# A change to a kernel

A Trainium2 kernel in Tile for eight cores. Each change is traced through the code before it is run; then its result is given, and at the end why.

## The inputs

From the reference program:

~~~python
kernel_name = 'mk_prb_d1_jaxref_r8_00d929'
~~~

The reference program's inputs, by name, type and shape, before any split over the cores:

~~~text
L0_attn_x: bfloat16 [32, 256, 128]
L0_attn_Wq: bfloat16 [128, 128]
L0_attn_bq: bfloat16 [128]
L0_attn_Wk: bfloat16 [128, 128]
L0_attn_bk: bfloat16 [128]
L0_attn_Wv: bfloat16 [128, 128]
L0_attn_bv: bfloat16 [128]
L0_attn_Wm: bfloat16 [128, 128]
L0_attn_bm: bfloat16 [128]
L0_ffn_w_ln1: bfloat16 [128]
L0_ffn_Wq: bfloat16 [128, 1024]
L0_ffn_Wkva: bfloat16 [128, 48]
L0_ffn_Wkvb: bfloat16 [16, 512]
L0_ffn_Wo: bfloat16 [1024, 128]
L0_ffn_w_ln2: bfloat16 [128]
L0_ffn_Wgate: bfloat16 [128, 8]
L0_ffn_expert_bias: bfloat16 [8]
L0_ffn_Wg: bfloat16 [8, 128, 64]
L0_ffn_Wu: bfloat16 [8, 128, 64]
L0_ffn_Wd: bfloat16 [8, 64, 128]
L0_ffn_sWg: bfloat16 [1, 128, 64]
L0_ffn_sWu: bfloat16 [1, 128, 64]
L0_ffn_sWd: bfloat16 [1, 64, 128]
~~~

## The kernel

This version passes the check below. Parts that the changes do not touch are left out, as marked.

~~~python
import numpy as np
from concourse import mybir, bass
from concourse import libnrt
F32 = mybir.dt.float32
BF = mybir.dt.bfloat16
FH = mybir.dt.float16
AL = mybir.AluOpType
AF = mybir.ActivationFunctionType
AX = mybir.AxisListType
PE, ACT, POOL, DVE, SP = (mybir.EngineType.PE, mybir.EngineType.Activation, mybir.EngineType.Pool,
                          mybir.EngineType.DVE, mybir.EngineType.SP)
NB = 4
EPS = 1e-5
ORDER = [(k, b) for b in range(4) for k in "MA"]
def input_shard_spec():
    return {"L0_attn_x": (("core_a", "core_b", "hbm"), None, None)}
def _consts():
    t = np.arange(256.0)
    f = 1.0 / 100000.0 ** (np.arange(0, 32, 2) / 32.0)
    ang = np.outer(np.repeat(f, 2), t)
    c, s = np.cos(ang), np.sin(ang)
    s[0::2] *= -1.0
    ident = np.eye(128)
    tq = np.concatenate([c, s, c, s], 0)
    tk = np.concatenate([np.tile(c, (4, 1)), np.tile(s, (4, 1))], 1)
    p = np.arange(128)
    hm = (p[:, None] // 8 == np.arange(16)[None, :]).astype(float)
    neg = np.where(np.arange(16)[None, None, :] > p[:, None, None], -60000.0, 0.0)
    neg = np.broadcast_to(neg, (128, 16, 16)).reshape(128, 256)
    tri = np.where(p[:, None] > p[None, :], -60000.0, 0.0)
    bd = np.zeros((128, 4, 8))
    for g in range(4):
        for q in range(128):
            bd[q, g, (4 * g + q // 32) % 8] = 1.0
    c0 = np.concatenate([ident, bd.reshape(128, 32)], 1).astype(np.float16)
    c1 = np.concatenate([tk, tq], 1).astype(np.float16)
    c2 = np.concatenate([hm, neg, tri], 1).astype(np.float16)
    return c0, c1, c2
def kernel(tc, ins, outs):
    nc = tc.nc
    I = {k[3:]: v for k, v in ins.items()}
# ... lines 42 to 47 left out
    kd = nc.dram_tensor("kd", [128, 1024], FH)
    md = nc.dram_tensor("md", [NB, 32, 128], FH)
    cd = nc.dram_tensor("cd", [NB, 8, 256], FH)
    from contextlib import ExitStack
    with ExitStack() as st:
# ... lines 53 to 55 left out
        pp = st.enter_context(tc.sbuf_pool(name="pp", bufs=5))
        psS = st.enter_context(tc.psum_pool(name="psS", bufs=2))
        psV = st.enter_context(tc.psum_pool(name="psV", bufs=2))
        psM = st.enter_context(tc.psum_pool(name="psM", bufs=2))
        def misc():
            return psM.tile([128, 512], F32, tag="m", name="m")
        fl = lambda ap: ap.rearrange("p a b -> p (a b)")
        def load(name, shape, ap, eng, dt=BF):
            t = cp.tile(shape, dt, name=name)
            eng.dma_start(out=t[:], in_=ap)
            return t
        x = cp.tile([128, 8, 128], BF, name="x")
# ... lines 68 to 71 left out
        wq = load("wq", [128, 16, 64], I["ffn_Wq"].rearrange("c (h d) -> c h d", h=16), nc.scalar)
        c1 = load("c1", [128, c1_np.shape[1]], c1_d[:, :], nc.scalar, FH)
        wkva = load("wkva", [128, 48], I["ffn_Wkva"][:, :], nc.sync)
        w1 = load("w1", [128, 1], I["ffn_w_ln1"].rearrange("(p o) -> p o", o=1), nc.sync)
        wkvb = load("wkvb", [16, 512], I["ffn_Wkvb"][:, :], nc.sync)
        for b in range(1, NB):
# ... lines 78 to 80 left out
        awv = load("awv", [128, 128], I["attn_Wv"][:, :], nc.sync)
        abq = load("abq", [128, 1], I["attn_bq"].rearrange("(p o) -> p o", o=1), nc.sync)
        abk = load("abk", [128, 1], I["attn_bk"].rearrange("(p o) -> p o", o=1), nc.sync)
        abv = load("abv", [1, 128], I["attn_bv"].rearrange("(o p) -> o p", o=1), nc.sync)
        c2 = load("c2", [128, c2_np.shape[1]], c2_d[:, :], nc.sync, FH)
        wo = cp.tile([128, 4, 128], BF, name="wo")
        for j in range(4):
            nc.sync.dma_start(out=wo[32 * j:32 * j + 32, :, :],
                              in_=I["ffn_Wo"].rearrange("(g j x) c -> j x g c", j=4, x=64)[j, 0:32])
        w2 = load("w2", [128, 1], I["ffn_w_ln2"].rearrange("(p o) -> p o", o=1), nc.sync)
        wgate = load("wgate", [128, 8], I["ffn_Wgate"][:, :], nc.sync)
        ebias = load("ebias", [1, 8], I["ffn_expert_bias"].rearrange("(o p) -> o p", o=1), nc.sync)
        wg = load("wg", [128, 8, 64], I["ffn_Wg"].rearrange("e c i -> c e i"), nc.sync)
        wu = load("wu", [128, 8, 64], I["ffn_Wu"].rearrange("e c i -> c e i"), nc.sync)
        swg = load("swg", [128, 64], I["ffn_sWg"][0], nc.sync)
        swu = load("swu", [128, 64], I["ffn_sWu"][0], nc.sync)
        wd = load("wd", [128, 4, 128], I["ffn_Wd"].rearrange("(r s) i c -> (s i) r c", s=2), nc.sync)
        swd = load("swd", [64, 128], I["ffn_sWd"][0], nc.sync)
        awm = load("awm", [128, 128], I["attn_Wm"][:, :], nc.sync)
        abm = load("abm", [1, 128], I["attn_bm"].rearrange("(o p) -> o p", o=1), nc.sync)
        ident = c0[:, 0:128]
        bd = c0[:, 128:160].rearrange("p (g i) -> p g i", g=4)
        tk = c1[:, 0:512]
        tq = c1[:, 512:768]
        hm = c2[:, 0:16]
        neg = c2[:, 16:272]
        tri = c2[:, 272:400]
        ones1 = cp.tile([1, 128], BF, name="ones1")
        mhalf = cp.tile([128, 16], F32, name="mhalf")
        VL = cp.tile([128, 8, 17], FH, name="VL")
        WLm = cp.tile([128, 4, 2, 4, 16], BF, name="WLm")
        junk = cp.tile([128, 512], BF, name="junk")
        QS = cp.tile([128, 4, 1024], FH, name="QS")
        KS = cp.tile([128, 4, 1024], FH, name="KS")
        V1 = cp.tile([128, 8, 16, 9], FH, name="V1")
        QR = cp.tile([128, 8, 1024], FH, name="QR")
        QL = cp.tile([128, 2, 1024], FH, name="QL")
        KR = cp.tile([128, 1024], FH, name="KR")
        KL = cp.tile([128, 4, 1024], FH, name="KL")
        QP = cp.tile([128, 1024], FH, name="QP")
        KP = cp.tile([128, 1024], FH, name="KP")
        xn = cp.tile([128, 8, 128], FH, name="xn")
        hn = cp.tile([128, 8, 128], FH, name="hn")
        xnT = cp.tile([128, 8, 128], FH, name="xnT")
        hT = cp.tile([128, 8, 128], FH, name="hT")
        zT = cp.tile([128, 8, 128], FH, name="zT")
        x2 = cp.tile([128, 8, 128], F32, name="x2")
        acc = cp.tile([128, 8, 128], FH, name="acc")
        fin = cp.tile([128, 8, 128], BF, name="fin")
        land = cp.tile([128, 8, 8, 128], BF, name="land")
        R = cp.tile([128, 2, 8, 16], F32, name="R")
        w1f = cp.tile([128, 1], F32, name="w1f")
        w2f = cp.tile([128, 1], F32, name="w2f")
        abqf = cp.tile([128, 1], F32, name="abqf")
        abkf = cp.tile([128, 1], F32, name="abkf")
        mvs = cp.tile([128, 8, 2], F32, name="mvs")
        rr_ = cp.tile([128, 8, 2], F32, name="rr_")
# ... lines 138 to 155 stand in the diff
        wqn = cp.tile([128, 16, 32], BF, name="wqn")
        WR = cp.tile([128, 8, 2, 2, 32], BF, name="WR")
        WKa = cp.tile([128, 4, 32], BF, name="WKa")
        WKb = cp.tile([128, 4, 32], BF, name="WKb")
        WQL = cp.tile([128, 2, 2, 64], FH, name="WQL")
# ... lines 161 to 271 stand in the diff
                for s in range(2):
                    rp = slice(64 * s, 64 * s + 64)
                    nc.tensor.matmul(S[:, s, oc], KL[rp, v, kc], QL[rp, i, qc], start=False, stop=False)
            tri_mask(S)
            return S
        def qk_A(b, p):
            S = psS.tile([128, 2, 512], F32, tag="s", name="s")
            g, jj = p // 2, 2 * (p % 2)
            for kb in range(2):
                kc = slice(256 * b + 128 * kb, 256 * b + 128 * kb + 128)
                qc = slice(256 * b + 128 * kb, 256 * b + 256)
                oc = slice(256 * kb, 256 + 128 * kb)
                for s in range(2):
                    rp = slice(32 * (jj + s), 32 * (jj + s) + 9)
# ... lines 286 to 365 stand in the diff
            lgv = mg[:, 0:16].rearrange("p (t e) -> p t e", t=2)
            sel = wk.tile([128, 2, 8], F32, name="sel")
# ... lines 368 to 429 stand in the diff
                for pr in range(4):
                    nc.tensor.matmul(oo, H[:, pr, 128 * t:128 * t + 128], wdf[:, pr, :], start=(pr == 0), stop=False)
                nc.tensor.matmul(oo, H[0:64, 4, 128 * t:128 * t + 128], wdh[:], start=False, stop=False)
# ... lines 433 to 440 stand in the diff
                me = int(arm) % 128
                at = lambda k: libnrt.logical_to_physical_core_id(arm.logical - r + k, arm.node_id_4)
                if r:
                    if b < NB:
                        sl = slice(2 * b, 2 * b + 2)
                        dst = libnrt.PhysicalAddress.from_phys(at(0), node_id=arm.node_id_4)
                        cc.remote_dma(land[:, r, sl, :], fin[:, sl, :], remote_sem=cc.sems[b], pid=dst.pnc, routing_id=dst.rid,
                                      dma_engine_mask=libnrt.get_dma_mask_from_physical(me, at(0)))
                else:
                    if b == 0:
                        cc.wait_entry_barrier(synchronizes=[])
                    if b < NB:
                        nc.sync.dma_start(out=out[b].rearrange("(t p) c -> p t c", p=128), in_=fin[:, 2 * b:2 * b + 2, :])
                    if b > 0:
                        c = b - 1
                        sl = slice(2 * c, 2 * c + 2)
                        n = sum(bin(libnrt.get_dma_mask_from_physical(at(k), me)).count("1") for k in range(1, 8))
                        cc.wait_inc(cc.sems[c], n, acquire=[land[:, 1:8, sl, :]])
                        for t in range(2):
# ... lines 460 to 472 stand in the diff
            nc.gpsimd.memset(WLm[:], 0.0)
# ... lines 474 to 594 stand in the diff
~~~

## The check

Each version is built for the chip and then run in the instruction-level simulator with its race detector on. The run must end, and the outputs must be finite and agree with the reference within bounds. A version can fail by a data race, a semaphore race, a deadlock, NaN or inf, wrong values, a read of memory that it has not written, or a refusal by the build. The simulator fills memory that was never written with NaN and refuses most reads of bytes that still belong to an earlier tile. Tile gives a tile its slot at its first write; tiles of one tag take their slots in the order in which the code first writes them, while other ready work may be reordered; a deadlock over slots is found when the kernel is built. The race detector takes semaphore waits and drains, with what follows from them, as order. Queue order serves between TensorE's matmuls and transposes, except in the row-tile case below; on another engine it does not order a compute instruction's write after an earlier compute instruction's read, whatever the distance. It also counts as data races, when nothing orders them, two engines on one PSUM bank and 32-partition quadrant, reads included; two matmuls from different row tiles of one tiling mode into one bank and quadrant; and two Pool instructions in which different Q7 cores both read or both write the same 16 partitions, the cores being counted from each operand's start partition. A wait on an engine's compute instruction covers its earlier compute instructions. Most reads of SBUF or PSUM bytes last written under another tensor's name are refused, padding included.

## Change 1, to the kernel above

~~~diff
--- before.py
+++ after.py
@@ -138,18 +138,23 @@
         rr0 = cp.tile([128, 8, 2], F32, name="rr0")
         nm = cp.tile([128, 8, 2], F32, name="nm")
         def stats(t0, t1):
+            n = t1 - t0
             for t in range(t0, t1):
+                yield D(.3)
                 bs = wk.tile([128, 6], F32, name="bs")
                 nc.vector.bn_stats(bs[:], x[:, t, :])
                 nc.vector.bn_aggr(mvs[:, t, :], bs[:])
-            n = t1 - t0
+            yield D(.15)
             nc.vector.tensor_scalar(rr0[:, t0:t1, 0], mvs[:, t0:t1, 1], EPS, None, AL.add)
             nc.vector.tensor_scalar(rr0[:, t0:t1, 1], mvs[:, t0:t1, 1], 1.0 + EPS, EPS * EPS, AL.mult, AL.add)
+            yield G(.34 + .32 * n)
             nc.gpsimd.tensor_tensor(rr_[:, t0:t1, :], rr0[:, t0:t1, :], mhalf[:, 0:2 * n].rearrange("p (a b) -> p a b", b=2), AL.pow)
+            yield D(.08)
             nc.vector.scalar_tensor_tensor(nm[:, t0:t1, :], rr_[:, t0:t1, :], -1.0, mvs[:, t0:t1, 0:1].broadcast_to([128, n, 2]), AL.mult, AL.mult)
         def norm(b, eng):
             for dst, i in ((hn, 1), (xn, 0)):
                 for k in (2 * b, 2 * b + 1):
+                    yield D(.23) if eng is nc.vector else G(.43)
                     eng.tensor_scalar(dst[:, k, :], x[:, k, :], rr_[:, k, i:i + 1], nm[:, k, i:i + 1], AL.mult, AL.add)
         identb = cp.tile([128, 128], BF, name="identb")
         wqT = cp.tile([128, 4, 128], BF, name="wqT")
@@ -161,111 +166,140 @@
         BD = cp.tile([128, 4, 8, 16], BF, name="BD")
         WVO = cp.tile([128, 2, 128], FH, name="WVO")
         def xpose(b):
+            yield P(512, 4, alloc=1)
             mt = misc()
             mh = mt[:].bitcast(FH)
             for t in range(2):
                 nc.tensor.transpose(mh[:, 128 * t:128 * t + 128], hn[:, 2 * b + t, :], ident)
+            for t in range(2):
                 nc.tensor.transpose(mh[:, 256 + 128 * t:256 + 128 * t + 128], xn[:, 2 * b + t, :], ident)
             sl = slice(2 * b, 2 * b + 2)
+            yield D(.26, need=[("f0",)])
             nc.vector.tensor_scalar(fl(hT[:, sl, :]), mh[:, 0:256], w1f[:], None, AL.mult)
+            yield D(.2, free=1, post=("xnT", b))
             nc.vector.tensor_copy(fl(xnT[:, sl, :]), mh[:, 256:512])
-        def mla_proj(b):
-            sl = slice(2 * b, 2 * b + 2)
+        def kproj(b):
             tok = slice(256 * b, 256 * b + 256)
-            h = fl(hT[:, sl, :])
+            h = fl(hT[:, 2 * b:2 * b + 2, :])
+            yield P(512, 2, alloc=1)
             mk = misc()
             nc.tensor.matmul(mk[:, 0:256], fl(WKa[:]), h, start=True, stop=True)
             nc.tensor.matmul(mk[:, 256:512], fl(WKb[:]), h, start=True, stop=True)
+            yield D(.6, free=1)
             tmp = wk.tile([128, 2, 256], F32, name="ktmp")
             nc.vector.tensor_tensor(fl(tmp[:]), mk[:], tk, AL.mult)
+            yield G(.68, post=("KR", b)) if b else D(.34, post=("KR", b))
             (nc.gpsimd if b else nc.vector).tensor_tensor(KR[:, tok], tmp[:, 0, :], tmp[:, 1, :], AL.add)
-            yield
-            yield from rope(b, 0)
-            for v in range(2):
-                ml = misc()
-                for u in range(2):
-                    nc.tensor.matmul(ml[:, 256 * u:256 * u + 256], WLm[:, 2 * v + u].rearrange("p a b c -> p (a b c)"), h, start=True, stop=True)
-                nc.scalar.copy(KL[:, 2 * v:2 * v + 2, tok], ml[:].rearrange("p (i t) -> p i t", i=2))
-                yield
+        def rope(b, rr):
+            tok = slice(256 * b, 256 * b + 256)
+            h = fl(hT[:, 2 * b:2 * b + 2, :])
+            yield P(512, 2, alloc=1)
+            mr = misc()
+            for u in range(2):
+                nc.tensor.matmul(mr[:, 256 * u:256 * u + 256], WR[:, 2 * rr + u].rearrange("p a b c -> p (a b c)"), h, start=True, stop=True)
+            yield D(.6, free=1, post=("QR", b, rr))
+            nc.vector.tensor_tensor(QR[:, 2 * rr:2 * rr + 2, tok], mr[:].rearrange("p (i t) -> p i t", i=2),
+                                    tq.unsqueeze(1).broadcast_to([128, 2, 256]), AL.mult)
+        def klproj(b, v):
+            tok = slice(256 * b, 256 * b + 256)
+            h = fl(hT[:, 2 * b:2 * b + 2, :])
+            yield P(512, 2, alloc=1)
+            ml = misc()
+            for u in range(2):
+                nc.tensor.matmul(ml[:, 256 * u:256 * u + 256], WLm[:, 2 * v + u].rearrange("p a b c -> p (a b c)"), h, start=True, stop=True)
+            yield A_(.48, free=1, post=("KL", b, v))
+            nc.scalar.copy(KL[:, 2 * v:2 * v + 2, tok], ml[:].rearrange("p (i t) -> p i t", i=2))
+        def qlproj(b):
+            tok = slice(256 * b, 256 * b + 256)
+            h = fl(hT[:, 2 * b:2 * b + 2, :])
+            yield P(512, 2, alloc=1)
             mq = misc()
             for i in range(2):
                 nc.tensor.matmul(mq[:, 256 * i:256 * i + 256], fl(WQL[:, i]), h, start=True, stop=True)
+            yield A_(.48, free=1, post=("QL", b))
             nc.scalar.copy(QL[:, :, tok], mq[:].rearrange("p (i t) -> p i t", i=2))
-            yield
+        def vlproj(b):
+            sl = slice(2 * b, 2 * b + 2)
+            yield P(32, 2, alloc=1)
             ml = misc()
             for t in range(2):
                 nc.tensor.matmul(ml[:, 16 * t:16 * t + 16], hT[:, 2 * b + t, :], wkva[:, 0:16], start=True, stop=True)
+            yield D(.1, free=1, post=("VL", b))
             nc.vector.tensor_copy(VL[:, sl, 0:16], ml[:, 0:32].rearrange("p (t r) -> p t r", t=2))
-            yield
+        def mla_proj(b):
+            yield from kproj(b)
+            yield from rope(b, 0)
+            yield from klproj(b, 0)
+            yield from qlproj(b)
+            yield from klproj(b, 1)
+            yield from vlproj(b)
             for rr in range(1, 4):
                 yield from rope(b, rr)
-        def rope(b, rr):
-            tok = slice(256 * b, 256 * b + 256)
-            h = fl(hT[:, 2 * b:2 * b + 2, :])
-            mr = misc()
-            for u in range(2):
-                nc.tensor.matmul(mr[:, 256 * u:256 * u + 256], WR[:, 2 * rr + u].rearrange("p a b c -> p (a b c)"), h, start=True, stop=True)
-            nc.vector.tensor_tensor(QR[:, 2 * rr:2 * rr + 2, tok], mr[:].rearrange("p (i t) -> p i t", i=2),
-                                    tq.unsqueeze(1).broadcast_to([128, 2, 256]), AL.mult)
-            yield
-        def proj(b):
-            norm(b, nc.gpsimd)
-            yield
-            xpose(b)
-            yield
-            yield from mla_proj(b)
         def attn1_proj(b):
             sl = slice(2 * b, 2 * b + 2)
             tok = slice(256 * b, 256 * b + 256)
             h = fl(xnT[:, sl, :])
+            yield P(512, 2, alloc=1, need=[("xnT", b)])
             mk = misc()
             nc.tensor.matmul(mk[:, 0:256], awk[:], h, start=True, stop=True)
             nc.tensor.matmul(mk[:, 256:512], awq[:], h, start=True, stop=True)
+            yield A_(.36)
             nc.scalar.activation(KP[:, tok], mk[:, 0:256], AF.Identity, bias=abkf[:])
+            nc.sync.dma_start(out=kd[:, tok], in_=KP[:, tok])
+            yield A_(.36, free=1)
             nc.scalar.activation(QP[:, tok], mk[:, 256:512], AF.Identity, bias=abqf[:])
-            nc.sync.dma_start(out=kd[:, tok], in_=KP[:, tok])
             nc.sync.dma_start(out=qd[:, tok], in_=QP[:, tok])
             for j in range(4):
                 for dst, sr in ((KS, kd), (QS, qd)):
                     nc.sync.dma_start(out=dst[32 * j:32 * j + 8, :, tok], in_=sr[32 * j:32 * j + 32, tok].rearrange("(g d) t -> d g t", g=4))
+            yield G(.57)
             KB = wk.tile([128, 16, 16], FH, name="KB")
             nc.gpsimd.tensor_tensor(KB[:], KP[:, 256 * b:256 * b + 16].unsqueeze(1).broadcast_to([128, 16, 16]),
                                     hm.unsqueeze(2).broadcast_to([128, 16, 16]), AL.mult)
-            yield
-            mv = misc()
-            for t in range(2):
-                nc.tensor.matmul(mv[:, 128 * t:128 * t + 128], xnT[:, 2 * b + t, :], awv[:], start=True, stop=False)
-                nc.tensor.matmul(mv[:, 128 * t:128 * t + 128], ones1[:], abv[:], start=False, stop=True)
-            nc.vector.tensor_copy(V1[:, sl, :, 0:8], mv[:, 0:256].rearrange("p (t h d) -> p t h d", t=2, h=16))
-            yield
+            yield P(768, 3, alloc=1)
             ms = misc()
             kb = fl(KB[:])
             nc.tensor.matmul(ms[:, 0:256], QP[:, 256 * b:256 * b + 128], kb, start=True, stop=False)
             nc.tensor.matmul(ms[:, 0:256], ident, neg, start=False, stop=True)
             nc.tensor.matmul(ms[:, 256:512], QP[:, 256 * b + 128:256 * b + 256], kb, start=True, stop=True)
+            yield D(.6, free=1)
             M = wk.tile([128, 32], F32, name="M")
             nc.vector.tensor_reduce(M[:].rearrange("p (h t) -> p t h", t=2), ms[:].rearrange("p (t h j) -> p t h j", j=16, t=2), AX.X, AL.max)
+            yield D(.1)
             Mn = wk.tile([128, 32], FH, name="Mn")
             nc.vector.tensor_scalar(Mn[:], M[:], -1.0, -40.0 * 8 ** 0.5, AL.mult, AL.add)
-            yield
+            yield P(128, 1, alloc=1)
             mt = misc()
             mh = mt[:].bitcast(FH)
             nc.tensor.transpose(mh[0:32, 0:128], Mn[:], ident)
+            yield D(.15, free=1)
             MT = wk.tile([32, 128], FH, name="MT")
             nc.vector.tensor_copy(MT[:], mh[0:32, 0:128])
             nc.sync.dma_start(out=md[b], in_=MT[:])
             for j in range(4):
                 nc.sync.dma_start(out=QS[32 * j + 8:32 * j + 9, :, tok], in_=md[b].rearrange("(j g t) k -> j g (t k)", t=2, j=4)[j:j + 1])
-            yield
-        PV = {}
+            yield X(6.0, post=("QS", b))
+        def v1proj(b):
+            sl = slice(2 * b, 2 * b + 2)
+            yield P(512, 4, alloc=1, need=[("xnT", b)])
+            mv = misc()
+            for t in range(2):
+                nc.tensor.matmul(mv[:, 128 * t:128 * t + 128], xnT[:, 2 * b + t, :], awv[:], start=True, stop=False)
+                nc.tensor.matmul(mv[:, 128 * t:128 * t + 128], ones1[:], abv[:], start=False, stop=True)
+            yield D(.33, free=1, post=("V1", b))
+            nc.vector.tensor_copy(V1[:, sl, :, 0:8], mv[:, 0:256].rearrange("p (t h d) -> p t h d", t=2, h=16))
+        PVT = {}
+        def tri_mask(S):
+            for s in range(2):
+                ov = S[:, s, :].rearrange("p (a q) -> p a q", q=128)[:, 0:3:2, :]
+                nc.tensor.matmul(ov, ident, tri.unsqueeze(1).broadcast_to([128, 2, 128]), start=False, stop=True)
         def qk_M(b, p):
             S = psS.tile([128, 2, 512], F32, tag="s", name="s")
             i, v = p // 4, p % 4
             for kb in range(2):
                 kc = slice(256 * b + 128 * kb, 256 * b + 128 * kb + 128)
                 qc = slice(256 * b + 128 * kb, 256 * b + 256)
-                w = 256 - 128 * kb
-                oc = slice(256 * kb, 256 * kb + w)
+                oc = slice(256 * kb, 256 + 128 * kb)
                 for s in range(2):
                     rp = slice(64 * s, 64 * s + 64)
                     nc.tensor.matmul(S[:, s, oc], KR[rp, kc], QR[rp, p, qc], start=(kb == 0), stop=False)
@@ -286,80 +320,84 @@
                     nc.tensor.matmul(S[:, s, oc], KS[rp, g, kc], QS[rp, g, qc], start=(kb == 0), stop=False)
             tri_mask(S)
             return S
-        def tri_mask(S):
-            for s in range(2):
-                ov = S[:, s, :].rearrange("p (a q) -> p a q", q=128)[:, 0:3:2, :]
-                nc.tensor.matmul(ov, ident, tri.unsqueeze(1).broadcast_to([128, 2, 128]), start=False, stop=True)
-        def pv(P, s, v0, v1, o0, o1):
-            nc.tensor.matmul(o0, P[:, s, 0:128], v0, start=True, stop=True)
-            nc.tensor.matmul(o1, P[:, s, 128:256], v0, start=True, stop=False)
-            nc.tensor.matmul(o1, P[:, s, 256:384], v1, start=False, stop=True)
-        def emit_pv(kind, b, p, P):
+        def pv(Pt, s, v0, v1, o0, o1):
+            nc.tensor.matmul(o0, Pt[:, s, 0:128], v0, start=True, stop=True)
+            nc.tensor.matmul(o1, Pt[:, s, 128:256], v0, start=True, stop=False)
+            nc.tensor.matmul(o1, Pt[:, s, 256:384], v1, start=False, stop=True)
+        def emit_pv(kind, b, p, Pt):
             if p == 0:
-                PV[kind, b] = [psV.tile([128, 512], F32, tag="v", name="v") for _ in range(2 if kind == "M" else 1)]
-            o = PV[kind, b]
+                PVT[kind, b] = [psV.tile([128, 512], F32, tag="v", name="v") for _ in range(2 if kind == "M" else 1)]
+            o = PVT[kind, b]
             for s in range(2):
                 if kind == "M":
                     h = p + 8 * s
-                    pv(P, s, VL[:, 2 * b, :], VL[:, 2 * b + 1, :], o[0][:, 17 * h:17 * h + 17], o[1][:, 17 * h:17 * h + 17])
+                    pv(Pt, s, VL[:, 2 * b, :], VL[:, 2 * b + 1, :], o[0][:, 17 * h:17 * h + 17], o[1][:, 17 * h:17 * h + 17])
                 else:
                     h = 4 * (2 * (p % 2) + s) + p // 2
                     ov = o[0][:, 0:288].rearrange("p (t h r) -> p t h r", t=2, h=16)
-                    pv(P, s, V1[:, 2 * b, h, :], V1[:, 2 * b + 1, h, :], ov[:, 0, h, :], ov[:, 1, h, :])
+                    pv(Pt, s, V1[:, 2 * b, h, :], V1[:, 2 * b + 1, h, :], ov[:, 0, h, :], ov[:, 1, h, :])
         def mla_fin(b):
-            o = PV[("M", b)]
+            yield X(0, need=[("PV", "M", b)])
+            o = PVT["M", b]
             A = wk.tile([128, 2, 16, 16], FH, name="A")
             for t in range(2):
                 ov = o[t][:, 0:272].rearrange("p (h r) -> p h r", r=17)
                 r = R[:, 0, 2 * b + t, :]
+                yield D(.5, post=("fv", "M", b, t))
                 nc.vector.reciprocal(r, ov[:, :, 16])
                 nc.vector.tensor_tensor(A[:, t], ov[:, :, 0:16], r.unsqueeze(2).broadcast_to([128, 16, 16]), AL.mult)
-            yield
+            yield P(512, 4, alloc=1)
             mt = misc()
             mh = mt[:].bitcast(FH)
             for t in range(2):
                 for kt in range(2):
                     nc.tensor.transpose(mh[:, 256 * t + 128 * kt:256 * t + 128 * kt + 128], fl(A[:, t, 8 * kt:8 * kt + 8, :]), ident)
+            yield D(.33, free=1)
             AT = wk.tile([128, 2, 2, 128], FH, name="AT")
             nc.vector.tensor_copy(AT[:].rearrange("p a b c -> p (a b c)"), mh[:, 0:512])
-            yield
+            yield P(512, 4, alloc=1, need=[("WVO",)])
             my = misc()
             for t in range(2):
                 for kt in range(2):
                     nc.tensor.matmul(my[:, 128 * t:128 * t + 128], AT[:, t, kt, :], WVO[:, kt, :], start=(kt == 0), stop=(kt == 1))
             sl = slice(2 * b, 2 * b + 2)
+            yield D(.34, free=1, post=("x2", b))
             nc.vector.tensor_tensor(x2[:, sl, :], my[:, 0:256].rearrange("p (t c) -> p t c", t=2), xn[:, sl, :], AL.add)
-            yield
         HB = {}
         def moe(b):
             sl = slice(2 * b, 2 * b + 2)
+            yield X(0, need=[("x2", b), ("KS",)])
             mv2 = wk.tile([128, 2, 2], F32, name="mv2")
             for t in range(2):
+                yield D(.3)
                 bs = wk.tile([128, 6], F32, name="bs2")
                 nc.vector.bn_stats(bs[:], x2[:, 2 * b + t, :])
                 nc.vector.bn_aggr(mv2[:, t, :], bs[:])
+            yield D(.25)
             ms = wk.tile([128, 2], F32, name="ms2")
             nc.vector.tensor_tensor(ms[:], mv2[:, :, 0], mv2[:, :, 0], AL.mult)
             nc.vector.scalar_tensor_tensor(ms[:], ms[:], EPS, mv2[:, :, 1], AL.add, AL.add)
+            yield G(.67)
             r2 = wk.tile([128, 2], F32, name="r2")
             nc.gpsimd.tensor_tensor(r2[:], ms[:], mhalf[:, 0:2], AL.pow)
             z = wk.tile([128, 2, 128], FH, name="z")
             for t in range(2):
+                yield G(.35)
                 nc.gpsimd.tensor_scalar(z[:, t, :], x2[:, 2 * b + t, :], r2[:, t:t + 1], 1.0, AL.mult, AL.mult)
-            nc.gpsimd.tensor_tensor(acc[:, sl, :], x2[:, sl, :], x[:, sl, :], AL.add)
-            yield
-            yield
+            yield P(256, 2, alloc=1)
             mt = misc()
             mh = mt[:].bitcast(FH)
             for t in range(2):
                 nc.tensor.transpose(mh[:, 128 * t:128 * t + 128], z[:, t, :], ident)
             zz = fl(zT[:, sl, :])
+            yield D(.26, free=1)
             nc.vector.tensor_scalar(zz, mh[:, 0:256], w2f[:], None, AL.mult)
-            yield
+            yield P(64, 4, alloc=1)
             mg = misc()
             for t in range(2):
                 nc.tensor.matmul(mg[:, 8 * t:8 * t + 8], zT[:, 2 * b + t, :], wgate[:], start=True, stop=False)
                 nc.tensor.matmul(mg[:, 8 * t:8 * t + 8], ones1[:], ebias[:], start=False, stop=True)
+            yield D(.35, free=1)
             m8 = wk.tile([128, 2, 8], F32, name="m8")
             for t in range(2):
                 nc.vector.max(m8[:, t, :], mg[:, 8 * t:8 * t + 8])
@@ -368,62 +406,81 @@
             nc.vector.tensor_tensor(sel[:], lgv, m8[:, :, 1:2].broadcast_to([128, 2, 8]), AL.is_ge)
             lg = wk.tile([128, 2, 8], F32, name="lg")
             nc.vector.tensor_tensor(lg[:], lgv, m8[:, :, 0:1].broadcast_to([128, 2, 8]), AL.subtract)
+            yield A_(.12)
             ex = wk.tile([128, 2, 8], F32, name="ex")
             nc.scalar.activation(ex[:], lg[:], AF.Exp)
-            yield
+            yield D(.6)
             nc.vector.tensor_tensor(ex[:], ex[:], sel[:], AL.mult)
             den = wk.tile([128, 2], F32, name="den")
             nc.vector.tensor_reduce(den[:], ex[:], AX.X, AL.add)
             nc.vector.reciprocal(den[:], den[:])
             cb = wk.tile([128, 2, 8], FH, name="cb")
             nc.vector.tensor_tensor(cb[:], ex[:], den[:].unsqueeze(2).broadcast_to([128, 2, 8]), AL.mult)
-            yield
+            yield P(256, 2, alloc=1)
             mc = misc()
             mch = mc[:].bitcast(FH)
             for t in range(2):
                 nc.tensor.transpose(mch[0:8, 128 * t:128 * t + 128], cb[:, t, :], ident)
+            yield D(.2, free=1, post=("cT", b), plus=5.5)
             cT = wk.tile([8, 256], FH, name="cT")
             nc.vector.tensor_copy(cT[:], mch[0:8, 0:256])
             nc.sync.dma_start(out=cd[b], in_=cT[:])
             CB = wk.tile([128, 4, 256], FH, name="CB")
             for hf in range(2):
                 nc.sync.dma_start(out=CB[64 * hf:64 * hf + 64], in_=cd[b].rearrange("(r s) t -> s r t", s=2)[hf:hf + 1].broadcast_to([64, 4, 256]))
-            yield
             H = hp.tile([128, 5, 256], BF, name="H")
             HB[b] = H
-            for pr in range(5):
+            HB["CB", b] = CB
+            yield X(0, post=("zT", b))
+        def experts(b, prs, last):
+            sl = slice(2 * b, 2 * b + 2)
+            yield X(0, need=[("zT", b)])
+            zz = fl(zT[:, sl, :])
+            H = HB[b]
+            for pr in prs:
                 n = 128 if pr < 4 else 64
+                yield P(512, 2, alloc=1)
                 gu = misc()
                 for k, (wr, ws) in enumerate(((wg, swg), (wu, swu))):
                     w = fl(wr[:, 2 * pr:2 * pr + 2, :]) if pr < 4 else ws[:]
                     nc.tensor.matmul(gu[0:n, 256 * k:256 * k + 256], w, zz, start=True, stop=True)
+                yield A_(.27)
                 th = wk.tile([128, 256], BF, name="th")
                 nc.scalar.activation(th[0:n], gu[0:n, 0:256], AF.Tanh, scale=0.5)
+                yield D(.34)
                 sg = wk.tile([128, 256], BF, name="sg")
                 nc.vector.scalar_tensor_tensor(sg[0:n], th[0:n], 1.0, gu[0:n, 0:256], AL.add, AL.mult)
+                yield D(.34, free=1)
                 nc.vector.tensor_tensor(H[0:n, pr, :], sg[0:n], gu[0:n, 256:512], AL.mult)
-                yield
-            nc.vector.tensor_tensor(H[:, 0:4, :], H[:, 0:4, :], CB[:], AL.mult)
-            yield
+            if not last:
+                yield X(0, post=("ex0", b))
+                return
+            yield D(.6, need=[("cT", b)], post=("H", b))
+            nc.vector.tensor_tensor(H[:, 0:4, :], H[:, 0:4, :], HB["CB", b][:], AL.mult)
+        def accum(b):
+            sl = slice(2 * b, 2 * b + 2)
+            yield G(.65, need=[("x2", b)], post=("acc", b))
+            nc.gpsimd.tensor_tensor(acc[:, sl, :], x2[:, sl, :], x[:, sl, :], AL.add)
         def attn1_fin(b):
             sl = slice(2 * b, 2 * b + 2)
-            ov = PV[("A", b)][0][:, 0:288].rearrange("p (t h r) -> p t h r", t=2, h=16)
+            yield X(0, need=[("PV", "A", b)])
+            ov = PVT["A", b][0][:, 0:288].rearrange("p (t h r) -> p t h r", t=2, h=16)
             r = R[:, 1, sl, :]
+            yield D(.27)
             nc.vector.reciprocal(r, ov[:, :, :, 8])
+            yield D(.34, post=("fv", "A", b, 0))
             A = wk.tile([128, 2, 16, 8], FH, name="A1")
             nc.vector.tensor_tensor(A[:], ov[:, :, :, 0:8], r.unsqueeze(3).broadcast_to([128, 2, 16, 8]), AL.mult)
-            yield
+            yield P(256, 2, alloc=1)
             mt = misc()
             mh = mt[:].bitcast(FH)
             for t in range(2):
                 nc.tensor.transpose(mh[:, 128 * t:128 * t + 128], fl(A[:, t]), ident)
+            yield D(.2, free=1)
             AT = hp.tile([128, 2, 128], FH, name="A1T")
             nc.vector.tensor_copy(fl(AT[:]), mh[:, 0:256])
-            HB["A", b] = AT
-            yield
-        def out_fin(b):
-            sl = slice(2 * b, 2 * b + 2)
-            H, AT = HB[b], HB["A", b]
+            yield P(1800, 16, alloc=1, need=[("H", b), ("acc", b), ("late",)])
+            H = HB[b]
             mo = misc()
             for t in range(2):
                 oo = mo[:, 128 * t:128 * t + 128]
@@ -433,8 +490,8 @@
                 nc.tensor.matmul(oo, ones1[:], abm[:], start=False, stop=False)
                 nc.tensor.matmul(oo, ident, acc[:, 2 * b + t, :], start=False, stop=False)
                 nc.tensor.matmul(oo, AT[:, t, :], awm[:], start=False, stop=True)
+            yield D(.33, free=1, post=("fin", b))
             nc.vector.tensor_copy(fl(fin[:, sl, :]), mo[:, 0:256])
-            yield
         def send(b, cc):
             for arm in tc.SwitchCoreId([POOL, SP], n=128):
                 r = arm.logical % 8
@@ -460,13 +517,199 @@
                             nc.sync.dma_start(out=out.rearrange("(r b) (t p) c -> b t p r c", r=8, p=128)[c, t, :, 1:8], in_=land[:, 1:8, 2 * c + t, :])
         wdf = cp.tile([128, 4, 128], BF, name="wdf")
         wdh = cp.tile([64, 128], BF, name="wdh")
-        def late_weights():
-            nc.gpsimd.tensor_scalar(wdf[:], wd[:], 0.5, 1.0, AL.mult, AL.mult)
-            nc.gpsimd.tensor_scalar(wdh[:], swd[:], 0.5, 1.0, AL.mult, AL.mult)
         def warm(n):
             d = psV.tile([128, 512], F32, tag="v", name="v")
             for _ in range(n):
                 nc.tensor.matmul(d[:], junk[:, 0:128], junk[:], start=True, stop=True)
+        def fold0():
+            yield X(3.2)
+            src = wkva[:, 16:48]
+            sw = wkva[:, 16:48].rearrange("p (i two) -> p i two", two=2)
+            yield D(.4)
+            nc.vector.tensor_copy(w1f[:], w1[:])
+            nc.vector.tensor_copy(WKa[:], src.unsqueeze(1).broadcast_to([128, 4, 32]))
+            wkb2 = WKb[:].rearrange("p r (i two) -> p r i two", two=2)
+            for k in range(2):
+                nc.vector.tensor_copy(wkb2[:, :, :, k], sw[:, :, 1 - k].unsqueeze(1).broadcast_to([128, 4, 16]))
+            yield X(0, post=("f0",))
+        def fold_lm():
+            yield X(3.2)
+            yield G(.6, post=("WLm",))
+            for v in range(4):
+                nc.gpsimd.tensor_copy(WLm[:, v, :, v, :], wkva[:, 0:16].unsqueeze(1).broadcast_to([128, 2, 16]))
+        def fold_r():
+            yield X(2.8)
+            for s in range(2):
+                qsrc = wq[:, 8 * s:8 * s + 8, 32:64]
+                q2 = qsrc.rearrange("p h (i two) -> p h i two", two=2)
+                db = WR[:, :, s, 1, :].rearrange("p h (i two) -> p h i two", two=2)
+                yield A_(.3)
+                nc.scalar.copy(WR[:, :, s, 0, :], qsrc)
+                for k in range(2):
+                    yield G(.25)
+                    nc.gpsimd.tensor_copy(db[:, :, :, k], q2[:, :, :, 1 - k])
+            yield X(0, post=("WR",))
+        def fold_ql():
+            yield X(2.8)
+            yield A_(.1)
+            nc.scalar.copy(identb[:], ident)
+            yield A_(.5)
+            nc.scalar.copy(wqn[:], wq[:, :, 0:32])
+            yield P(600, 8, alloc=1)
+            mt = misc()
+            mtb = mt[:].bitcast(BF)
+            for g in range(4):
+                nc.tensor.transpose(mtb[:, 512 + 16 * g:512 + 16 * g + 16], wkvb[:, 128 * g:128 * g + 128], identb[0:16, 0:16])
+            for g in range(4):
+                nc.tensor.transpose(mtb[:, 128 * g:128 * g + 128], fl(wqn[:, 4 * g:4 * g + 4, :]), identb[:])
+            yield A_(.48)
+            nc.scalar.copy(fl(wqT[:]), mtb[:, 0:512])
+            yield D(.6, free=1)
+            nc.vector.tensor_tensor(BD[:], mtb[:, 512:576].rearrange("p (g r) -> p g r", g=4).unsqueeze(2).broadcast_to([128, 4, 8, 16]),
+                                    bd.unsqueeze(3).broadcast_to([128, 4, 8, 16]), AL.mult)
+            yield P(256, 4, alloc=1)
+            ml = misc()
+            for g in range(4):
+                i0 = (4 * g) % 8
+                nc.tensor.matmul(ml[:, 64 * g:64 * g + 64], wqT[:, g, :], fl(BD[:, g, i0:i0 + 4, :]), start=True, stop=True)
+            yield D(.33, free=1, post=("WQL",))
+            nc.vector.tensor_copy(WQL[:].rearrange("p i s c -> p s i c"), ml[:, 0:256].rearrange("p (s i c) -> p s i c", s=2, i=2))
+        def fold_late():
+            yield X(6.0)
+            yield G(1.7)
+            nc.gpsimd.memset(KS[:].bitcast(F32), float(np.frombuffer(np.uint32(0x3C003C00).tobytes(), np.float32)[0]))
+            yield G(.2)
+            nc.gpsimd.memset(V1[:, :, :, 8:9], 1.0)
+            yield D(.3)
+            nc.vector.tensor_copy(abqf[:], abq[:])
+            nc.vector.tensor_copy(abkf[:], abk[:])
+            nc.vector.tensor_copy(w2f[:], w2[:])
+            yield X(0, post=("KS",))
+            yield X(6.0)
+            yield P(512, 4, alloc=1, need=[("WQL",)])
+            mv = misc()
+            for kt in range(2):
+                for gg in range(2):
+                    g = 2 * kt + gg
+                    nc.tensor.matmul(mv[:, 128 * kt:128 * kt + 128], fl(BD[:, g]), wo[:, g, :], start=(gg == 0), stop=(gg == 1))
+            yield D(.33, free=1, post=("WVO",))
+            nc.vector.tensor_copy(fl(WVO[:]), mv[:, 0:256])
+            yield G(.6)
+            nc.gpsimd.tensor_scalar(wdf[:], wd[:], 0.5, 1.0, AL.mult, AL.mult)
+            yield G(.26)
+            nc.gpsimd.tensor_scalar(wdh[:], swd[:], 0.5, 1.0, AL.mult, AL.mult)
+            yield X(0, post=("late",))
+        def chain(*gens):
+            for g in gens:
+                yield from g
+        def wait(*names):
+            yield X(0, need=list(names))
+        def delay_until(step):
+            yield X(0, need=[("step", step)])
+        steps = [(k, b, p) for k, b in ORDER for p in range(8)]
+        NS = len(steps)
+        start = {(k, b): 8 * i for i, (k, b) in enumerate(ORDER)}
+        Sb, Pb = {}, {}
+        qk = {"M": qk_M, "A": qk_A}
+        def qk_chain():
+            for s, (k, b, p) in enumerate(steps):
+                need = [("E", s - 2)] if s >= 2 else []
+                if k == "M":
+                    need += [("QR", b, p // 2), ("KL", b, p % 4 // 2), ("QL", b), ("KR", b)]
+                else:
+                    need += [("QS", b)]
+                yield P((768 if k == "M" else 384) + 512, 6, need=need, post=("S", s))
+                Sb[s] = qk[k](b, p)
+        def exp_chain():
+            for s, (k, b, p) in enumerate(steps):
+                yield A_(.69, need=[("S", s)], post=[("E", s), ("step", s)])
+                Pt = pp.tile([128, 2, 384], BF, tag="P", name="P")
+                nc.scalar.activation(Pt[:], Sb.pop(s)[:, :, 0:384], AF.Exp, scale=0.125 if k == "M" else 8 ** -0.5)
+                Pb[s] = Pt
+        def pv_chain():
+            prevs = {}
+            for s, (k, b, p) in enumerate(steps):
+                need = [("E", s)]
+                if p == 0:
+                    need += [("VL", b) if k == "M" else ("V1", b)]
+                    if k == "M" and b > 0:
+                        need += [("fv", "M", b - 1, 0), ("fv", "M", b - 1, 1), ("fv", "A", b - 1, 0)]
+                    elif k == "A":
+                        need += [("fv", "M", b, 0), ("fv", "M", b, 1)]
+                yield P(100, 6, need=need, post=("PV", k, b) if p == 7 else None)
+                emit_pv(k, b, p, Pb.pop(s))
+        def out_chain(cc):
+            for b in range(NB):
+                yield X(0, need=[("fin", b)])
+                send(b, cc)
+                yield X(3.0)
+            send(NB, cc)
+        class Op:
+            def __init__(self, eng, dur, alloc=0, free=0, need=(), post=None, plus=0.0):
+                self.eng, self.dur, self.alloc, self.free, self.need = eng, dur, alloc, free, list(need)
+                self.post = post if isinstance(post, list) else [post] if post else []
+                self.plus = plus
+        def D(d, **k):
+            return Op("D", d, **k)
+        def G(d, **k):
+            return Op("G", d, **k)
+        def A_(d, **k):
+            return Op("A", d, **k)
+        def X(d, **k):
+            return Op("X", d, **k)
+        def P(cols, n, **k):
+            return Op("P", cols / 1950.0 + .012 * n, **k)
+        SEM = 0.2
+        def run(chains):
+            clk = dict(P=0.0, A=0.0, D=0.0, G=0.0)
+            ev = {}
+            rel = [0.0, 0.0]
+            live = []
+            for i, (pri, g) in enumerate(chains):
+                op = next(g, None)
+                if op is not None:
+                    live.append(dict(pri=pri, g=g, op=op, t=0.0, eng="X", own=[], i=i))
+            nalloc = 0
+            rels = {-1: 0.0, -2: 0.0}
+            while live:
+                best = None
+                for c in live:
+                    op = c["op"]
+                    if any(n not in ev for n in op.need):
+                        continue
+                    t = c["t"] + (SEM if c["eng"] != op.eng and op.eng != "X" else 0.0)
+                    for n in op.need:
+                        t = max(t, ev[n] + SEM)
+                    if op.alloc:
+                        if nalloc - NMISC not in rels:
+                            continue
+                        t = max(t, rels[nalloc - NMISC] + SEM)
+                    ready = t
+                    if op.eng != "X":
+                        t = max(t, clk[op.eng])
+                    key = (t + (0 if op.eng == "X" else c["pri"]), ready, c["i"])
+                    if best is None or key < best[0]:
+                        best = (key, c, t)
+                if best is None:
+                    raise RuntimeError("stuck: " + str([(c["op"].eng, c["op"].need, c["op"].alloc) for c in live]))
+                _, c, t = best
+                op = c["op"]
+                if op.alloc:
+                    c["own"].append(nalloc)
+                    nalloc += 1
+                end = t + op.dur
+                if op.eng != "X":
+                    clk[op.eng] = end
+                if op.free:
+                    rels[c["own"].pop(0)] = end
+                for n in op.post:
+                    ev[n] = end + op.plus
+                c["t"], c["eng"] = end, op.eng
+                c["op"] = next(c["g"], None)
+                if c["op"] is None:
+                    live.remove(c)
+            return clk, ev
+        NMISC = 2
         with tc.manual_schedule(engines={PE, ACT, DVE, POOL}):
             nc.vector.memset(junk[:], 0.0)
             nc.gpsimd.memset(mhalf[:], -0.5)
@@ -474,121 +717,17 @@
             nc.gpsimd.memset(VL[:, :, 16:17], 1.0)
             nc.gpsimd.memset(ones1[:], 1.0)
             warm(9)
-            stats(0, 2)
-            nc.vector.tensor_copy(w1f[:], w1[:])
-            nc.scalar.copy(identb[:], ident)
-            nc.scalar.copy(wqn[:], wq[:, :, 0:32])
-            src = wkva[:, 16:48]
-            sw = wkva[:, 16:48].rearrange("p (i two) -> p i two", two=2)
-            nc.vector.tensor_copy(WKa[:], src.unsqueeze(1).broadcast_to([128, 4, 32]))
-            wkb2 = WKb[:].rearrange("p r (i two) -> p r i two", two=2)
-            for k in range(2):
-                nc.vector.tensor_copy(wkb2[:, :, :, k], sw[:, :, 1 - k].unsqueeze(1).broadcast_to([128, 4, 16]))
-            for s in range(2):
-                qsrc = wq[:, 8 * s:8 * s + 8, 32:64]
-                q2 = qsrc.rearrange("p h (i two) -> p h i two", two=2)
-                db = WR[:, :, s, 1, :].rearrange("p h (i two) -> p h i two", two=2)
-                nc.scalar.copy(WR[:, :, s, 0, :], qsrc)
-                for k in range(2):
-                    nc.gpsimd.tensor_copy(db[:, :, :, k], q2[:, :, :, 1 - k])
-            for v in range(4):
-                nc.gpsimd.tensor_copy(WLm[:, v, :, v, :], wkva[:, 0:16].unsqueeze(1).broadcast_to([128, 2, 16]))
-            norm(0, nc.vector)
-            mt = misc()
-            mtb = mt[:].bitcast(BF)
-            for g in range(4):
-                nc.tensor.transpose(mtb[:, 512 + 16 * g:512 + 16 * g + 16], wkvb[:, 128 * g:128 * g + 128], identb[0:16, 0:16])
-            for g in range(4):
-                nc.tensor.transpose(mtb[:, 128 * g:128 * g + 128], fl(wqn[:, 4 * g:4 * g + 4, :]), identb[:])
-            warm(3)
-            xpose(0)
-            nc.scalar.copy(fl(wqT[:]), mtb[:, 0:512])
-            warm(2)
-            mp = mla_proj(0)
-            next(mp)
-            nc.vector.tensor_tensor(BD[:], mtb[:, 512:576].rearrange("p (g r) -> p g r", g=4).unsqueeze(2).broadcast_to([128, 4, 8, 16]),
-                                    bd.unsqueeze(3).broadcast_to([128, 4, 8, 16]), AL.mult)
-            ml = misc()
-            for g in range(4):
-                i0 = (4 * g) % 8
-                nc.tensor.matmul(ml[:, 64 * g:64 * g + 64], wqT[:, g, :], fl(BD[:, g, i0:i0 + 4, :]), start=True, stop=True)
-            nc.vector.tensor_copy(WQL[:].rearrange("p i s c -> p s i c"), ml[:, 0:256].rearrange("p (s i c) -> p s i c", s=2, i=2))
-            warm(2)
-            for _ in range(5):
-                next(mp)
-            nc.gpsimd.memset(KS[:].bitcast(F32), float(np.frombuffer(np.uint32(0x3C003C00).tobytes(), np.float32)[0]))
-            nc.gpsimd.memset(V1[:, :, :, 8:9], 1.0)
-            def rest():
-                yield from mp
-                nc.vector.tensor_copy(abqf[:], abq[:])
-                nc.vector.tensor_copy(abkf[:], abk[:])
-                yield
-                yield from attn1_proj(0)
-                mv = misc()
-                for kt in range(2):
-                    for gg in range(2):
-                        g = 2 * kt + gg
-                        nc.tensor.matmul(mv[:, 128 * kt:128 * kt + 128], fl(BD[:, g]), wo[:, g, :], start=(gg == 0), stop=(gg == 1))
-                nc.vector.tensor_copy(fl(WVO[:]), mv[:, 0:256])
-                nc.vector.tensor_copy(w2f[:], w2[:])
-                yield
-            def stat(b):
-                stats(2 * b, 2 * b + 2)
-                yield
-                yield
             with tc.collective(replica_groups=[list(range(8))], shared_outs=[land[:]], sems=NB) as cc:
-                steps = [(k, b, p) for k, b in ORDER for p in range(8)]
-                NS = len(steps)
-                start = {(k, b): 8 * i for i, (k, b) in enumerate(ORDER)}
-                LAG = 2
-                lanes = [
-                    [(0, rest())] + [g for b in range(1, NB) for g in ((16 * b - 14, stat(b)), (16 * b - 14, proj(b)), (16 * b - 13, attn1_proj(b)))],
-                    [(start["M", b] + 7 + LAG, mla_fin(b)) for b in range(NB)],
-                    [(start["M", b] + 7 + LAG + 3, moe(b)) for b in range(NB)],
-                    [(start["A", b] + 7 + LAG, attn1_fin(b)) for b in range(NB)],
-                ]
-                outs_at = {}
-                S, P = {}, {}
-                done_moe, done_fin = set(), set()
-                def advance(lane, s, n):
-                    L = lanes[lane]
-                    while n and L and L[0][0] <= s:
-                        try:
-                            next(L[0][1])
-                            n -= 1
-                        except StopIteration:
-                            L.pop(0)
-                            if lane == 2:
-                                done_moe.add(NB - 1 - len(L))
-                            if lane == 3:
-                                done_fin.add(NB - 1 - len(L))
-                sent = set()
-                def flush():
-                    for b in range(NB):
-                        if b in done_moe and b in done_fin and b not in sent:
-                            for _ in out_fin(b):
-                                pass
-                            send(b, cc)
-                            sent.add(b)
-                qk = {"M": qk_M, "A": qk_A}
-                S[0] = qk[steps[0][0]](*steps[0][1:])
-                s = 0
-                while s < NS or len(sent) < NB:
-                    if s < NS:
-                        k, b, p = steps[s]
-                        Pt = pp.tile([128, 2, 384], BF, tag="P", name="P")
-                        nc.scalar.activation(Pt[:], S.pop(s)[:, :, 0:384], AF.Exp, scale=0.125 if k == "M" else 8 ** -0.5)
-                        P[s] = Pt
-                    if s + 1 < NS:
-                        S[s + 1] = qk[steps[s + 1][0]](*steps[s + 1][1:])
-                    if 0 <= s - LAG < NS:
-                        emit_pv(*steps[s - LAG], P.pop(s - LAG))
-                    advance(1, s, 1)
-                    advance(3, s, 1)
-                    advance(0, s, 2 if s < 8 else 1)
-                    advance(2, s, 1)
-                    flush()
-                    if s == 1:
-                        late_weights()
-                    s += 1
-                send(NB, cc)
+                L = [(-1.0, qk_chain()), (-.6, exp_chain()), (-.5, pv_chain())]
+                L += [(-.4, mla_fin(b)) for b in range(NB)] + [(-.4, attn1_fin(b)) for b in range(NB)]
+                L += [(-.3, fold0()), (-.3, fold_lm()), (-.3, fold_ql()), (-.3, fold_r()), (0, fold_late())]
+                L += [(-.3, chain(stats(0, 2), norm(0, nc.vector), xpose(0), kproj(0), wait(("WR",)), rope(0, 0), rope(0, 1), vlproj(0), rope(0, 2), rope(0, 3)))]
+                L += [(-.3, chain(wait(("WQL",), ("KR", 0)), qlproj(0))), (-.3, chain(wait(("WLm",), ("KR", 0)), klproj(0, 0), klproj(0, 1)))]
+                for b in range(1, NB):
+                    L += [(0, chain(delay_until(16 * b - 15), stats(2 * b, 2 * b + 2), norm(b, nc.gpsimd), xpose(b), mla_proj(b)))]
+                for b in range(NB):
+                    L += [(-.1, chain(wait(("KS",)), attn1_proj(b))), (0, v1proj(b))]
+                    L += [(0, moe(b)), (0, accum(b)), (0, chain(experts(b, [0, 1, 2, 3, 4], True)))]
+                L += [(0, out_chain(cc))]
+                clk, ev = run(L)
+                print("model", clk, max(ev[("fin", b)] for b in range(NB)))
~~~

### Trace

**Step 1. Hunks, in order.**
- `stats`, `norm` become generators yielding costed operations; buffers are unchanged.
- `xpose`, `kproj`, `rope`, `klproj`, `qlproj`, `vlproj`, `attn1_proj` and `v1proj` are split. Each yields `P(..., alloc=1)` before `misc()` (tag "m", `bufs=2`) and `free=1` on its last reader.
- `tri_mask`, `pv`, `emit_pv` are moved or renamed (`PVT`, `Pt`).
- `mla_fin`, `moe`, `experts`, `accum`, `attn1_fin` gain events; `out_fin` merges into `attn1_fin`.
- Weight preparation becomes `fold0`, `fold_lm`, `fold_r`, `fold_ql`, `fold_late`.
- New `qk_chain`, `exp_chain`, `pv_chain`, `out_chain` and `run`, a list scheduler that fixes the emission order.
- The hand-written loop with `LAG = 2` is removed. Pools `pp` (`bufs=5`), `psS` (2), `psV` (2) are untouched.

**Step 2. When is code emitted?** `run` picks the smallest key, sets `ev[n]` for `op.post`, then calls `next(c["g"])`, which emits the code behind that yield before anything else is picked. So an event in `ev` means its instructions precede the consumer's in program order. Code before a first yield only forms slices, so starting every generator emits nothing early.

**Step 3. Is any buffer read before its writer is emitted?**
- `w1f`, `WKa`, `WKb`: `xpose` has `need=[("f0",)]`, and `kproj(0)` follows it.
- `WR`: `wait(("WR",))` before `rope(0, 0)`.
- `WLm`, `WQL`: waits on block 0. Later blocks wait on `("step", 1)` or later, which stands behind S(0) and thus behind KL and QL.
- `abqf`, `abkf`, the `KS` fill, V1's ones column: `wait(("KS",))` before `attn1_proj`; QS follows it.
- `WVO`, `x2`, `zT`, `cT`, `H`, `acc`: named in the `need` lists; `wdf` is covered there by `("late",)`.

The data order closes.

**Step 4. Can tag "m" over-allocate or the model stick?** Allocation n requires `nalloc - NMISC` in `rels`, so two tiles live at most, matching `bufs=2`. `fold_ql` frees `mt` at the BD operation, its last reader. `xpose` holds its tile across `need=[("f0",)]`, but `fold0` allocates none. No holder waits for another allocation.

**Step 5. psV and psS.** M takes two "v" tiles and A one. `pv_chain` asks for `("fv", "M", b, 0/1)` before A(b), and for all three `fv` events before M(b+1). For psS, `need = [("E", s - 2)]` matches two slots. Both close.

The old loop emitted pv for step s-2 in the same pass as exp s, so at most three or so P tiles were live. Now `exp_chain` has only `need=[("S", s)]`, and `qk_chain` needs `("E", s - 2)` and the operands. Nothing names a pv step. The question becomes whether the priorities keep pv close.

The key is `t + c["pri"]`: qk -1.0, exp -.6, pv -.5. For an A step, qk lasts 896/1950 + .072 = .53, exp .69, pv .12, and an event costs .2.

**Step 7. Hand run of A(0), steps 8 to 15.** Step 8 waits for `("QS", 0)`, which `X(6.0)` posts late, so pv 0..7 and the `fv` events of M(0) can catch up in that pause. Let qk 8 start at time 0, with ACT and PE free of other work.
- qk 8: 0 to .53. qk 9: .53 to 1.06 (E6, E7 are old).
- exp 8: .73 to 1.42. exp 9: 1.42 to 2.11.
- qk 10: t = 1.62, key .62. pv 8 is ready at 1.62, key 1.12. qk 10 wins, ending 2.15.
- qk 11: t = 2.31, key 1.31; pv 8: t = 2.15, key 1.65. qk 11 wins, ending 2.84.
- exp 10: start 2.35, key 1.75, end 3.04; pv 8 now has key 2.34. exp 10 wins.
- qk 12: t = 3.24, key 2.24, against pv 8 at 2.34. qk 12 wins, ending 3.77.
- exp 11: start 3.04, key 2.44, end 3.73; pv 8 key 3.27. exp 11 wins.
- qk 13: t = 3.93, key 2.93, against 3.27. qk 13 wins, ending 4.46.
- exp 12: start 3.97, key 3.37, end 4.66; pv 8 key 3.96. exp 12 wins.
- qk 14: t = 4.86, key 3.86, against 3.96. qk 14 wins, ending 5.39.
- exp 13: start 4.66, key 4.06, end 5.35; pv 8 key 4.89. exp 13 wins.
- qk 15: t = 5.55, key 4.55, against 4.89. qk 15 wins.

pv loses whenever the PE gap before the next qk is under .5. The gaps after qk 10 are .16, .40, .16, .40, .16, and other PE work has a worse priority than pv, so it does not break the pattern.

**Step 8. What does this order do to slots?** P tiles 8 to 12 hold all five `pp` slots, each released only by its pv. exp 13 is the sixth first write of tag "P" from step 8 on and needs the slot read by pv 8. On PE the emitted order is qk 14, qk 15, then pv 8. qk 15 writes the "s" slot of step 13, whose reader is exp 13. So exp 13 waits for pv 8, pv 8 stands behind qk 15 on PE, and qk 15 waits for exp 13. That is a cycle. `tc.manual_schedule(engines={PE, ACT, ...})` names both engines, so their emitted order is taken as the executed order; its internals are not printed. With PE's order taken so, pv 8 cannot overtake qk 15.

**Step 9. Could something break the pattern?** An unrelated ACT operation of more than .1 just before exp 10 or exp 12 could widen a gap past .5 and let a single pv through. exp already has the best ACT priority, and starved PE chains feed few ACT operations. M steps are no kinder: qk takes .73, the period is about .91 and the gap about .18, so pv is starved there too until an operand is missing. Where QR for block 1 is ready, starvation runs on through step 16 and beyond. A missing QR or QS event is the only real rescue, and within A(0) no such event is left.

**Step 10. Remaining places.** `hp` and `wk` sizes are among the lines left out; their tiles are mostly local to one chain. `send` keeps its code and still follows `("fin", b)` in `out_chain`; `send(NB, cc)` comes last. Names such as `D`, `G`, `P`, `X` are bound before `run` calls any generator. The new GpSimd operations use SBUF operands only.

**Step 11. Forecast.** Data order, psM, psS and psV all close. The open place is `pp`: no event limits exp against pv, and the model's own keys put exp 13 and qk 15 ahead of pv 8. A slot cycle found during the build is expected. The doubt lies in perturbations of a .1 margin and in the unseen scheduling mode.

Verdict before the run: it deadlocks (chance of passing: 27 in 100).

### Result

The version deadlocked.

~~~text
concourse.bass_interp.DeadlockException: Deadlock detected!
Tile P_731 (needed by I-732, InstActivation from kernel.py::627) is waiting for a slot of tag 'P' (without tag= or offset=, a tile's tag is its name) of pool 'pp' (bufs=5); all of that tag's slots are held by P_686, P_695, P_704, P_713, P_722.
Tile s_733 (needed by I-734, InstMatmult from kernel.py::320) is waiting for a slot of tag 's' (without tag= or offset=, a tile's tag is its name) of pool 'psS' (bufs=2); all of that tag's slots are held by s_715, s_724.
If the tiles on a line above must be live at the same time, raise bufs= for their tag or give some of them another tag.
Core 0, ins I-735, InstMatmult from kernel.py::320 deadlocked waiting for instruction I-734, InstMatmult from kernel.py::320 to start in instruction I-735
Core 0, ins I-736, InstMatmult from kernel.py::320 deadlocked waiting for instruction I-735, InstMatmult from kernel.py::320 to start in instruction I-736
Core 0, ins I-738, InstMatmult from kernel.py::295 deadlocked waiting for instruction I-735, InstMatmult from kernel.py::320 to start in instruction I-738
Core 0, ins I-738, InstMatmult from kernel.py::295 deadlocked waiting for instruction I-737, InstMatmult from kernel.py::320 to start in instruction I-738
Core 0, ins I-738, InstMatmult from kernel.py::295 deadlocked waiting for instruction I-736, InstMatmult from kernels/tile_own_4
~~~

## Trying a fix

Step 8 of the trace found this cycle. P_731 lacks a 'pp' slot behind P_686 to P_722, and s_733 lacks a 'psS' slot behind s_715 and s_724. The cut message leaves step numbers open. `exp_chain` needs an event from the pv five steps back.

~~~diff
--- before.py
+++ after.py
@@ -623,5 +623,6 @@
         def exp_chain():
             for s, (k, b, p) in enumerate(steps):
-                yield A_(.69, need=[("S", s)], post=[("E", s), ("step", s)])
+                need = [("S", s)] + ([("pv", s - 5)] if s >= 5 else [])
+                yield A_(.69, need=need, post=[("E", s), ("step", s)])
                 Pt = pp.tile([128, 2, 384], BF, tag="P", name="P")
                 nc.scalar.activation(Pt[:], Sb.pop(s)[:, :, 0:384], AF.Exp, scale=0.125 if k == "M" else 8 ** -0.5)
@@ -637,5 +638,5 @@
                     elif k == "A":
                         need += [("fv", "M", b, 0), ("fv", "M", b, 1)]
-                yield P(100, 6, need=need, post=("PV", k, b) if p == 7 else None)
+                yield P(100, 6, need=need, post=[("pv", s)] + ([("PV", k, b)] if p == 7 else []))
                 emit_pv(k, b, p, Pb.pop(s))
         def out_chain(cc):
~~~

With five slots, exp s is emitted only after pv s-5, so qk s+2 follows that pv on PE too. Every pv need comes from earlier steps or from projections released by earlier steps, so `run` should not stick. The emission order changes after the first stall. The unseen `wk` and `hp` buffer counts may then hide another slot cycle between blocks, which is the main doubt. Chance of passing: 80 in 100.

The patched version passed the check.

The run confirms that bounding exp by `("pv", s - 5)` lets the build order the program; the patched version was not run on a chip. It cures the fault and gives up only exp running more than five steps ahead of pv, which `bufs=5` forbids anyway. "Projections released by earlier steps" is false for block 0: no step releases its projections. The feared `wk` or `hp` cycle was a guess at left-out lines, and none showed.

## Why change 1 failed

The rule comes from the check: a tile takes its slot at its first write, in written order, so the pv that releases a slot has to be written before the work that its engine keeps behind the new tile. Before the change `emit_pv(*steps[s - LAG], P.pop(s - LAG))` with `LAG = 2` gave that order: at most three P tiles had a pv not yet emitted.

On a chip. The build stops while the instructions are being ordered, so no program exists and nothing reaches a chip.

The trace in hindsight. Steps 6 to 8 decided it, and their recounted numbers (.53, .69, gaps of .16 and .40) hold. That the message shows steps 8 to 15 is likely; it names no step.

Step 9 is false twice. Its ACT operation cannot get in: by the hand run ACT idles only .24 before exp 10 and exp 12, and every other chain with ACT work has a priority at least .3 worse than exp's -.6. "Only real rescue" leaves out KL, QL and KR, which `qk_chain` also needs for an M step.

Steps 7 and 9 rest on a guess about a clean start and free engines, and step 8 on unprinted scheduling internals. The failing run bears out the starvation and the cycle where it stopped. The passing run adds that an event from pv to exp was all that was missing, so steps 3 to 5 left no second fault behind.

To carry over. When a hand-written interleaving is replaced by a scheduler that orders emission by modelled time and priority, check for every pool tag that the reader that releases the slot is emitted before the writer of the new tile, or at least before any work behind which that reader would then have to wait. An event from that reader to the writer is the direct way to get this.
